# A change to a kernel

A Trainium2 kernel in raw Bass. Each change is traced through the code before it is run; then its result is given, and at the end why.

## The inputs

From the reference program:

~~~python
kernel_name = 'mk_macaron_d1_jaxref_r4_fd6251'
_drawn_inputs = setup_inputs
def setup_inputs(seed: int=0):
    np.random.seed(seed)
    _w = jnp.asarray
    def _L0_attn_setup():
        import jax, jax.numpy as jnp
        import numpy as np
        D_MODEL = 512
        N_HEADS = 16
        SEQ_LEN = 512
        BATCH = 2
        BIAS_MAX = 8.0
        def alibi_bias(n_heads, seq_len, dtype):
            pos = jnp.arange(1 - seq_len, 1, dtype=dtype)
            m = jnp.arange(1, n_heads + 1, dtype=dtype) * (BIAS_MAX / n_heads)
            slopes = 1.0 / 2.0 ** m
            return pos[None, :] * slopes[:, None]
        key = jax.random.key(seed)
        k1, k2, k3 = jax.random.split(key, 3)
        s = 1.0 / np.sqrt(D_MODEL)
        x = jax.random.normal(k1, (BATCH, SEQ_LEN, D_MODEL), dtype=jnp.float32)
        Wqkv = jax.random.normal(k2, (3 * D_MODEL, D_MODEL), dtype=jnp.float32) * s
        b_qkv = jnp.zeros((3 * D_MODEL,), dtype=jnp.float32)
        Wout = jax.random.normal(k3, (D_MODEL, D_MODEL), dtype=jnp.float32) * s
        b_out = jnp.zeros((D_MODEL,), dtype=jnp.float32)
        return {'x': x, 'Wqkv': Wqkv, 'b_qkv': b_qkv, 'Wout': Wout, 'b_out': b_out}
    _L0_attn_in = _L0_attn_setup()
    def _L0_ffn_setup():
        import jax, jax.numpy as jnp
        import numpy as np
        B, S, H, I, E, K = (4, 1024, 512, 256, 32, 4)
        key = jax.random.key(seed)
        k1, k2, k3, k4, k5, k6 = jax.random.split(key, 6)
        hidden_states = jax.random.normal(k1, (B, S, H), dtype=jnp.float32)
        topk_idx = jax.random.randint(k2, (B * S, K), 0, E)
        w = jax.random.uniform(k3, (B * S, K), dtype=jnp.float32)
        topk_weight = w / jnp.sum(w, axis=-1, keepdims=True)
        scale = 0.02
        gate_weight = jax.random.normal(k4, (E, I, H), dtype=jnp.float32) * scale
        up_weight = jax.random.normal(k5, (E, I, H), dtype=jnp.float32) * scale
        down_weight = jax.random.normal(k6, (E, H, I), dtype=jnp.float32) * scale
        return {'hidden_states': hidden_states, 'gate_weight': gate_weight, 'up_weight': up_weight, 'down_weight': down_weight, 'topk_idx': topk_idx, 'topk_weight': topk_weight}
    _L0_ffn_in = _L0_ffn_setup()
    _d = {'L0_attn_x': _L0_attn_in['x'], 'L0_attn_Wqkv': _L0_attn_in['Wqkv'], 'L0_attn_b_qkv': _L0_attn_in['b_qkv'], 'L0_attn_Wout': _L0_attn_in['Wout'], 'L0_attn_b_out': _L0_attn_in['b_out'], 'L0_ffn_gate_weight': _L0_ffn_in['gate_weight'], 'L0_ffn_up_weight': _L0_ffn_in['up_weight'], 'L0_ffn_down_weight': _L0_ffn_in['down_weight'], 'L0_ffn_topk_idx': _L0_ffn_in['topk_idx'], 'L0_ffn_topk_weight': _L0_ffn_in['topk_weight']}
    _x0 = _d['L0_attn_x']
    _d['L0_attn_x'] = jax.random.normal(jax.random.fold_in(jax.random.key(seed), 1), (8, 512, 512), dtype=_x0.dtype)
    del _x0
    return _d
def setup_inputs(seed=0):
    import zlib
    import numpy as np
    out = dict(_drawn_inputs(seed))
    spreads = {'L0_attn_b_qkv': (0.0, 0.1), 'L0_attn_b_out': (0.0, 0.1)}
    factors = {'L0_ffn_gate_weight': 3.013,
     'L0_ffn_up_weight': 2.941,
     'L0_ffn_down_weight': 2.949,
     'L0_ffn_topk_weight': 6.257}
    for name, (base, spread) in spreads.items():
        noise = np.random.default_rng([zlib.crc32(name.encode()), seed]).standard_normal(out[name].shape)
        drawn = base * np.exp(spread * noise) if base else spread * noise
        out[name] = jnp.asarray(drawn.astype(out[name].dtype))
    for name, factor in factors.items():
        out[name] = (out[name] * factor).astype(out[name].dtype)
    return out
~~~

## The kernel

This version passes the check below. Parts that the changes do not touch are left out, as marked.

~~~python
from contextlib import ExitStack
import concourse.bass as bass
from concourse import mybir
P = 128
ALU = mybir.AluOpType
ACT = mybir.ActivationFunctionType
AX = mybir.AxisListType
F32 = mybir.dt.float32
F32R = mybir.dt.float32r
BF16 = mybir.dt.bfloat16
I32 = mybir.dt.int32
T, D, E, K, I = 4096, 512, 32, 4, 256
B, S, H, HD = 8, 512, 16, 32
# ... lines 14 to 17 left out
DC = D // P
# ... lines 19 to 21 left out
NS = 4
SLOT0 = 4
EPS = 1e-5
NEG = -1e30
# ... lines 26 to 33 left out
C_ID, C_MQ, C_MK, C_ONE, C_KEEP = 0, P, 2 * P, 3 * P, 4 * P
C_TRI, C_ROW, C_COL, C_END = C_KEEP, C_KEEP + P, C_KEEP + P + 256, C_KEEP + P + 257
# ... lines 36 to 48 left out
def moments(v, spare, st, k):
    v.sem_inc(spare, 1)
    return v.bn_aggr(st[:, k, 6:8], st[:, k, 0:6])
def inverse_deviation(g, spare, done, turn, st, rstd):
    g.sem_inc(spare, 1)
    g.tensor_scalar(rstd[:, 0, :], st[:, :, 7], EPS, None, ALU.add).then_inc(done, 1)
    g.wait_ge(done, turn * 2 + 1)
    g.tensor_tensor(rstd[:, 0, :], rstd[:, 0, :], rstd[:, 1, :], ALU.pow).then_inc(done, 1)
def route(nc, tb, const_d, idx_d, wk_d, x_d, x1_d, xn_d):
    with ExitStack() as c:
        sb = lambda name, shape, dt=F32: c.enter_context(nc.sbuf_tensor(f"r_{name}", shape, dt))
        sem = lambda name: c.enter_context(nc.semaphore(f"r_{name}"))
# ... lines 61 to 71 left out
        prev, ends, nblk, first, last, off = (small[:, n, :] for n in range(6))
# ... lines 73 to 83 left out
        ps_pair = c.enter_context(nc.psum_tensor("r_ps_pair", [P, 2, NB], F32))
        s_in, s_v, s_cnt, s_pre = sem("in"), sem("v"), sem("cnt"), sem("pre")
        s_pos, s_eq, s_valp, s_valc = sem("pos"), sem("eq"), sem("valp"), sem("valc")
        s_mm, s_ln, s_spare, s_spare_g = sem("mm"), sem("ln"), tb["spare"]["v"], tb["spare"]["g"]
# ... lines 88 to 91 left out
        cst, cst_r = tb["cst"], sb("cst", [P, C_END - C_KEEP])
        def routing(column, n):
            return cst_r[:, ds(column - C_KEEP, n)]
        def row(n):
            return routing(C_ROW, n)
        with nc.Block() as block:
            @block.sync
            def _(sp):
                sp.dma_start(cst[:, :], const_d[:, 0:C_KEEP]).then_inc(s_in, 16)
                sp.dma_start(cst_r[:, :], const_d[:, C_KEEP:C_END]).then_inc(s_in, 16)
                sp.dma_start(idx[:, :], idx_d).then_inc(s_in, 16)
                for k in range(4):
                    sp.dma_start(xt[:, k, :], x_d[k * P:(k + 1) * P, :]).then_inc(s_x[k], 16)
                    sp.sem_inc(s_o[k], 16)
# ... lines 106 to 117 left out
            def _(v):
# ... lines 119 to 144 left out
                v.tensor_tensor(weq[:, :, :], tidxf[:, :].unsqueeze(2).to_broadcast([P, NT * K, E]),
                                row(E).unsqueeze(1).to_broadcast([P, NT * K, E]), ALU.is_equal).then_inc(s_weq, 1)
# ... lines 147 to 166 left out
                def chunk(q, h):
# ... lines 168 to 171 left out
                    v.tensor_tensor(eqc[:, h, :, :],
                                    posf[:, 1, ds(q * CH, CH)].unsqueeze(2).to_broadcast([P, CH, NB]),
                                    row(NB).unsqueeze(1).to_broadcast([P, CH, NB]),
# ... lines 175 to 192 left out
                ch.step(v.tensor_scalar(pair[:, 0, :], ps_pair[:, 1, :], float(J), -1.0, ALU.mult, ALU.add))
                ch.step(v.tensor_scalar(pair[:, 1, :], ps_pair[:, 0, :], 0.0, float(FAR), ALU.is_equal, ALU.mult))
                ch.step(v.tensor_tensor(pair[:, 0, :], pair[:, 0, :], ps_pair[:, 0, :], ALU.add))
                ch.step(v.tensor_tensor(pair[:, 0, :], pair[:, 0, :], pair[:, 1, :], ALU.add))
# ... lines 197 to 200 left out
                for h in range(2):
                    ch.step(v.tensor_scalar(trash[:, h:h + 1], routing(C_COL, 1), float(T + h * P), None, ALU.add))
                    ch.step(v.tensor_scalar(ends_of[:, :, h], ends_of[:, :, h], trash[:, h:h + 1], None, ALU.min))
                ch.step(v.tensor_copy(tb["tok"][:, :], pair[:, 0, :]))
                ch.step(v.tensor_tensor(ended[:, :, :], last[0:1, :].unsqueeze(1).to_broadcast([1, NB + 2, E]),
                                        cst_r[0:1, C_ROW - C_KEEP:C_ROW - C_KEEP + NB + 2].unsqueeze(2).to_broadcast([1, NB + 2, E]),
                                        ALU.is_le))
                ch.step(v.tensor_reduce(bt[:, 0, :], ended[:, :, :], AX.X, ALU.add))
# ... lines 209 to 212 left out
                ch.step(v.tensor_tensor_scan(bt[:, 2, :], bt[:, 1, :], bt[:, 1, :], 2.0, ALU.add, ALU.max))
                ch.step(v.tensor_scalar(bt[:, 4, :], cst_r[0:1, C_ROW - C_KEEP:C_ROW - C_KEEP + NB + 2],
                                        float(OB - 1), None, ALU.add))
# ... lines 216 to 218 left out
                ch.step(v.tensor_tensor(bt[:, 4, :], bt[:, 4, :], bt[:, 1, :], ALU.add))
                ch.step(v.tensor_scalar(bt[:, 4, :], bt[:, 4, :], -1.0, 16.0, ALU.add, ALU.mult))
# ... lines 221 to 225 left out
                ch.step(v.tensor_tensor(bt[:, 3, :], bt[:, 3, :], bt[:, 2, :], ALU.add))
                ch.step(v.tensor_scalar(bt[:, 3, :], bt[:, 3, :], float(WROW), float(SLOT0), ALU.mult, ALU.add))
# ... lines 228 to 250 left out
            def _(g):
# ... lines 252 to 259 left out
                ch.step(g.tensor_tensor(wd[:, :, :], part[:, :, 0, :], part[:, :, 1, :], ALU.add))
                ch.step(g.tensor_tensor(wd[:, :, :], wd[:, :, :], part[:, :, 2, :], ALU.add))
                ch.step(g.tensor_tensor(wd[:, :, :], wd[:, :, :], part[:, :, 3, :], ALU.add))
# ... lines 263 to 273 left out
            def _(pe):
                pe.sem_inc(s_mm, 2)
                pe.wait_ge(s_cnt, 1)
                pe.matmul(ps_cnt[:, 0, :], routing(C_TRI, P), cnt[:, :], start=True, stop=True)
                pe.matmul(ps_cnt[:, 1, :], cst[:, C_ONE:C_ONE + P], cnt[:, :], start=True,
                          stop=True).then_inc(s_pre, 1)
                def place(q, h, first, last):
                    pe.wait_ge(s_valp, q + 1)
                    pe.wait_ge(s_valc, q + 1)
                    for j in range(CH):
                        mm = pe.matmul(ps_pair[:, :, :].rearrange("p a n -> p (a n)"), eqp[:, h, j, :],
                                       val[:, h, j, :, :].rearrange("p a n -> p (a n)"),
                                       start=(first and j == 0), stop=(last and j == CH - 1),
                                       skip_group_check=True)
                    mm.then_inc(s_mm, 1)
# ... lines 289 to 295 left out
def moe(nc, tb, name, w_d, xn_d, x_d):
    with ExitStack() as c:
        sb = lambda n, shape, dt=F32: c.enter_context(nc.sbuf_tensor(f"{name}_{n}", shape, dt))
        ps = lambda n: c.enter_context(nc.psum_tensor(f"{name}_{n}", [P, 2, 512], F32))
        sem = lambda n: c.enter_context(nc.semaphore(f"{name}_{n}"))
# ... lines 301 to 304 left out
        xh, xl = sb("xh", [P, 2, DC, P], F32R), sb("xl", [P, 2, DC, P], F32R)
# ... lines 306 to 316 left out
        s_spare_a, s_spare_v, s_spare_s = (tb["spare"][e] for e in "avs")
# ... lines 318 to 322 left out
        ident = tb["cst"][:, C_ID:C_ID + P]
# ... lines 324 to 339 left out
        with nc.Block() as block:
            @block.sync
            def _(sp):
# ... lines 343 to 347 left out
                def load(b, r, h):
# ... lines 349 to 355 left out
                    with sp.Else():
                        sp.sem_inc(s_raw[h][r], 16)
# ... lines 358 to 364 left out
                def go(b, r):
# ... lines 366 to 368 left out
                    else:
                        want = sp.value_load(blk[0:1, 3, ds(b, 1)], min_val=0, max_val=16 * (NB // OB))
                        sp.wait_ge(s_sca[(r + OB - 1) % OB], want)
                        sp.sem_inc(s_spare_s, 1)
                    if not below(b, 2):
                        sp.wait_ge(s_sca[(r + OB - 2) % OB], landed(b - 2, (r + OB - 2) % OB))
                    sp.sem_inc(s_go, 1)
# ... lines 376 to 391 left out
            def _(g):
# ... lines 393 to 395 left out
                def gather(b, n, fetched):
                    g.wait_ge(s_it, fetched)
                    if not below(b, XB):
                        g.sem_inc(s_spare, 1)
                        g.wait_ge(s_xh, b - (XB - 1))
                    g.sem_inc(s_spare, 1)
                    g.indirect_dma_start(xg[:, n % XB, :], None, xn_d, bass.IndirectOffsetOnAxis(it[:, n:n + 1], 0),
                                         bounds_check=tok_max, oob_is_err=False).then_inc(s_gat[n % XB], 16)
                def scatter(b, n):
                    g.wait_ge(s_ob, b + 1)
                    g.sem_inc(s_spare, 1)
                    g.wait_ge(s_go, b + 1)
                    g.sem_inc(s_spare, 1)
                    g.indirect_dma_start(x_d, bass.IndirectOffsetOnAxis(it[:, n:n + 1], 0), ob[:, n % OB, :], None,
                                         compute_op=ALU.add).then_inc(s_sca[n % OB], 16)
# ... lines 411 to 433 left out
            def _(pe):
                def turn_x(b, j, r):
                    pe.wait_ge(s_gat[r], rounds(b, r) + 16)
                    if not below(b, 2):
                        pe.wait_ge(s_xl, b - 1)
                    for k in range(DC):
                        mm = pe.transpose(psx[:, j, k * P:(k + 1) * P], xg[:, r, k * P:(k + 1) * P], ident)
                    mm.then_inc(s_xt, 1)
                def gate_up(b, j, r, chunks):
                    at = pe.snap(slot[r], min_val=0, max_val=TOP)
# ... lines 444 to 450 left out
                    for k in chunks:
                        cols = ds(at + k * 2 * I, 2 * I)
                        for n, (x, w) in enumerate(((xh, wh), (xh, wl), (xl, wh))):
                            mm = pe.matmul(psg[:, j, :], x[:, j, k, :], w[:, cols],
                                           start=(k == 0 and n == 0), stop=(k == DC - 1 and n == 2))
                    if chunks[-1] == DC - 1:
                        mm.then_inc(s_gu, 1)
                def down(b, j, r):
                    at = pe.snap(slot[r], min_val=0, max_val=TOP)
# ... lines 460 to 463 left out
                    for k in range(IC):
                        cols = ds(at + (GU + k * D), D)
                        for n, (h, w) in enumerate(((hh, wh), (hh, wl), (hl, wh))):
                            mm = pe.matmul(pso[:, j, :], h[:, j, k, :], w[:, cols],
                                           start=(k == 0 and n == 0), stop=(k == IC - 1 and n == 2))
                    mm.then_inc(s_dn, 1)
                def turn_h(b, j):
# ... lines 471 to 473 left out
                    for k in range(IC):
                        mm = pe.transpose(psh[:, j, k * P:(k + 1) * P], hm[:, j, k * P:(k + 1) * P], ident)
                    mm.then_inc(s_ht, 1)
                slot = [pe.alloc_register(f"{name}_slot{r}") for r in range(NS)]
                def find_slot(b, r):
                    pe.reg_load(slot[r], blk[0:1, 2, ds(b, 1)])
                def turn(b, r):
# ... lines 481 to 484 left out
                    if there(b + 1):
                        turn_x(b + 1, 1 - j, (r + 1) % XB)
# ... lines 487 to 490 left out
                turn_x(0, 0, 0)
# ... lines 492 to 496 left out
            def _(a):
# ... lines 498 to 500 left out
                def weights_high(b, r, q):
                    at = a.snap(new[r], min_val=0, max_val=TOP)
                    if q in (0, 2):
                        a.wait_ge(s_raw[q // 2][r], (b - r) * (16 // NS) + 16)
                        a.sem_inc(s_spare_a, 1)
                        if q == 0 and not below(b, NS):
                            a.wait_ge(s_dn, b - (NS - 1))
                            a.sem_inc(s_spare_a, 1)
# ... lines 509 to 514 left out
                def rows_high(b, j, r):
                    e = a.snap(expert, min_val=0, max_val=E - 1)
                    a.wait_ge(s_xt, b + 1)
                    if not below(b, 2):
                        a.wait_ge(s_gu, b - 1)
                    a.activation(wcol[:, r:r + 1], xg[:, r, ds(e + D, 1)], ACT.Copy)
                    a.activation(xh[:, j, :, :], psx[:, j, :].rearrange("p (k n) -> p k n", k=DC),
                                 ACT.Copy).then_inc(s_xh, 1)
# ... lines 523 to 530 left out
                def result(b, j, r):
                    a.wait_ge(s_dn, b + 1)
                    if not below(b, OB):
                        a.sem_inc(s_spare_a, 1)
# ... lines 535 to 543 left out
                def turn(b, r):
# ... lines 545 to 547 left out
                    if there(b + 1):
                        rows_high(b + 1, 1 - j, (r + 1) % XB)
# ... lines 550 to 565 left out
                for b in range(3):
# ... lines 567 to 569 left out
                    if b == 0:
                        find_expert(0)
                        rows_high(0, 0, 0)
# ... lines 573 to 577 left out
            def _(v):
# ... lines 579 to 581 left out
                def weights_low(b, r, q):
                    at = v.snap(new[r], min_val=0, max_val=TOP)
                    v.wait_ge(s_wh[q], b + 1)
                    v.sem_inc(s_spare_v, 1)
# ... lines 586 to 597 left out
                def rows_low(b, j):
                    v.wait_ge(s_xh, b + 1)
                    v.tensor_tensor(xl[:, j, :, :], psx[:, j, :].rearrange("p (k n) -> p k n", k=DC),
# ... lines 601 to 632 left out
                        rows_low(0, 0)
                blocks(v, turn)
                product_low(NB - 1, 1)
def attend(nc, tb, d):
    NG, HG, TB = H // 4, 4, S // P
    CQ = 3 * D
# ... lines 639 to 645 stand in the diff
        for g in range(NG):
            if not (last and g >= 2):
                found += [("q", g), ("k", g)]
            if g == 1 and not last:
                found += [("x", t) for t in range(TB)]
            if g == 3 and not last:
                found += [("v", t) for t in range(TB)]
            if not (last and g == 3):
# ... lines 654 to 662 left out
    class Bank:
# ... lines 664 to 668 left out
        def number(self, name, i):
            return self.base + self.order.index((name, i))
        def bank(self, name, i):
            return (self.order.index((name, i)) + (0 if self.first else N0)) % 2
# ... lines 673 to 680 left out
        def freed(self, name, i):
            return self.reads(self.order.index((name, i)) - 1)
        def read(self, name, i):
            return self.reads(self.order.index((name, i)) + 1)
    with ExitStack() as c:
        sb = lambda n, shape, dt=F32: c.enter_context(nc.sbuf_tensor(f"a_{n}", shape, dt))
        ps = lambda n, shape: c.enter_context(nc.psum_tensor(f"a_{n}", shape, F32))
        sem = lambda n: c.enter_context(nc.semaphore(f"a_{n}"))
        cst = tb["cst"]
        ident = cst[:, C_ID:C_ID + P]
# ... lines 691 to 697 stand in the diff
        bias_r, brow = biases[0:H, :, :], biases[32:34, :, :]
        xt = sb("xt", [P, TB, D])
        xn = sb("xn", [P, RX, D])
        free = sb("free", [P, 1])
        xth, xtl = sb("xth", [P, DC, S], F32R), sb("xtl", [P, DC, S], F32R)
        vt = sb("vt", [P, TB, D])
        mx = sb("mx", [P, 2, HG * TB])
        small = sb("small", [34, P], F32R)
        ones2 = small[32:34, :]
        mh, ml = biases[64:64 + HG * TB, 0, 0:P], small[0:HG * TB, :]
        pt = [sb("pt0", [P, HG, S]), sb("pt1", [P, HG, S - P])]
        ct = sb("ct", [P, S])
        cth, ctl = sb("cth", [P, DC, S], F32R), sb("ctl", [P, DC, S], F32R)
        x2 = sb("x2", [P, TB, D])
        st, rstd = sb("st", [P, 2, 4, 8]), sb("rstd", [P, 2, 2, 4])
        s_spare_v, s_spare_g, s_spare_s = (tb["spare"][e] for e in "vgs")
        with ExitStack() as c1:
            bias, ones_r = xt[0:H, 0, :], qk3[0:H, 0, 0, :]
            rows, rows_l, ones = xt[32:33, 1:3, :], xth[32:33, 0:2, :], xt[32:34, 0, 0:P]
            sem1 = lambda n: c1.enter_context(nc.semaphore(f"a_{n}"))
            s_wh, s_wl, s_rows, s_in, s_c, s_bh, s_bl = (sem1(n) for n in ("wh", "wl", "rows", "in", "c", "bh", "bl"))
            s_ld = [sem1(f"ld{r}") for r in range(RY)]
            pieces = [(k, n) for n in range(4) for k in range(DC)]
            half = lambda w, k, n: wqkv[w][:, k, n * D:(n + 1) * D] if n < 3 else wout[w][:, k, :]
            with nc.Block() as block:
                @block.sync
                def _(sp):
                    for i, (k, n) in enumerate(pieces):
# ... lines 726 to 729 left out
                    sp.wait_ge(s_c, 2)
                    for row in (0, 1):
                        for st_, at in ((stq, 3 * HD), (stk, 3 * HD + 2)):
                            sp.dma_start(raw(st_[at + row:at + row + 1, :, :]),
                                         raw(qk3[0:2 * HG, 0, 0, :])).then_inc(s_rows, 16)
# ... lines 735 to 738 left out
                def _(a):
# ... lines 740 to 742 left out
                    for i, (k, n) in enumerate(pieces):
# ... lines 744 to 747 left out
                    a.activation(bqk[:, 0:DC], bqk[:, 0:DC], ACT.Copy, scale=SCALE)
                    a.activation(biases[32:33, :, :], rows, ACT.Copy).then_inc(s_bh, 1)
                @block.vector
                def _(v):
                    for i, (k, n) in enumerate(pieces):
# ... lines 753 to 759 left out
                def _(g):
                    g.memset(ones, 1.0)
                    g.memset(bias_r[:, 1, :].bitcast(F32), 1.0).then_inc(s_c, 1)
                    g.wait_ge(s_c, 1)
                    g.tensor_copy(ones2, ones)
                    g.tensor_copy(ones_r, bias_r[:, 1, :].bitcast(F32)).then_inc(s_c, 1)
                    g.wait_ge(s_c, 2)
                    g.wait_ge(s_in, 48)
# ... lines 768 to 774 stand in the diff
        s_xin = sem("xin")
        s_st, s_mom, s_rd, s_xn = sem("st"), sem("mom"), sem("rd"), sem("xn")
        s_w, s_wfa, s_wfd = sem("w"), sem("wfa"), sem("wfd")
        s_xh, s_qc, s_qh, s_stk = sem("xh"), sem("qc"), sem("qh"), sem("stk")
        s_a, s_am, s_mh, s_mr = sem("a"), sem("am"), sem("mh"), sem("mr")
        s_b, s_e, s_pv = sem("b"), sem("e"), sem("pv")
# ... lines 781 to 786 left out
        with nc.Block() as block:
            @block.sync
            def _(sp):
                def load_x(b):
                    if not (whole(b) and b == 0):
                        sp.wait_ge(s_xn, b * TB)
                    sp.sem_inc(s_spare_s, 1)
                    sp.dma_start(xt[:, :, :], d["x1"][ds(b * S, S), :].rearrange("(t p) n -> p t n", p=P)
                                 ).then_inc(s_xin, 16)
                def stacks(u, g4):
                    slot = (g4 % 2) * HG
# ... lines 798 to 800 left out
                    for j in range(HG):
                        rows = slice(j * HD, (j + 1) * HD)
                        for n, to in enumerate((stq, stk)):
                            sp.dma_start(raw(to[0:3 * HD, slot + j, :]), raw(qk3[rows, n, :, :])).then_inc(s_stk, 16)
                    for r in range(2):
                        sp.dma_start(raw(stk[3 * HD + r:3 * HD + r + 1, slot:slot + HG, :]),
                                     raw(bias_r[g4 * HG:(g4 + 1) * HG, r, :])).then_inc(s_stk, 16)
                def residual(b):
                    if not (whole(b) and b == 0):
                        sp.wait_ge(s_x2o, b * 16)
                        sp.sem_inc(s_spare_s, 1)
                        sp.wait_ge(s_n2, b * TB + 1)
                        sp.sem_inc(s_spare_s, 1)
                    sp.dma_start(x2[:, :, :], d["x1"][ds(b * S, S), :].rearrange("(t p) n -> p t n", p=P)
                                 ).then_inc(s_xr, 16)
                def batch(b):
                    last = whole(b)
                    for g in range(NG):
                        if g == 0 and not last:
                            load_x(b + 1)
                        if not (last and g >= 2):
                            stacks(b * NG + (g + 2), (g + 2) % NG)
# ... lines 823 to 831 left out
            def _(g):
# ... lines 833 to 835 left out
                def split_context(b, g4):
                    u = b * NG + g4
                    g.wait_ge(s_ct, u + 1)
                    g.sem_inc(s_spare_g, 1)
                    g.wait_ge(s_w, b * NU + N0)
                    g.sem_inc(s_spare_g, 1)
                    g.tensor_copy(cth[:, g4, :], ct[:, :]).then_inc(s_cc, 1)
                    g.wait_ge(s_cc, u + 1)
                    g.tensor_tensor(ctl[:, g4, :], ct[:, :], cth[:, g4, :].bitcast(F32),
                                    ALU.subtract).then_inc(s_ch, 1)
                def outputs(b):
                    at = ds(b * S, S)
                    inverse(b, 1, s_mom2, s_rd2)
                    g.wait_ge(s_x2, b + 1)
                    g.sem_inc(s_spare_g, 1)
                    g.dma_start(d["x2"][at, :].rearrange("(t p) n -> p t n", p=P), x2[:, :, :]).then_inc(s_x2o, 16)
                    for t in range(TB):
                        g.wait_ge(s_n2, b * TB + (t + 2))
                        g.sem_inc(s_spare_g, 1)
                        g.dma_start(d["xn"][ds(b * S + t * P, P), 0:D], xn[:, t % RX, :]).then_inc(s_n2o[t % RX], 16)
# ... lines 856 to 864 stand in the diff
                    batch(b)
                batch(B - 1)
                g.wait_ge(s_x2o, 16 * B)
                for r in range(RX):
                    g.wait_ge(s_n2o[r], stored(B, r))
            @block.tensor
            def _(pe):
                def take(bk, name, i):
                    acts, vecs = bk.freed(name, i)
                    for s, n in ((s_wfa, acts), (s_wfd, vecs)):
                        if not (bk.first and n == 0):
                            pe.wait_ge(s, n)
                    return psw[:, bk.bank(name, i), :]
                def product(out, lhs, rhs, chunks, begun=False):
                    for k in chunks:
                        for n, (p, q) in enumerate(((0, 0), (0, 1), (1, 0))):
                            mm = pe.matmul(out, lhs[p](k), rhs[q](k), start=(k == 0 and n == 0 and not begun),
                                           stop=(k == DC - 1 and n == 2))
                    return mm
                def biased(out, which, lhs, rhs):
                    pe.matmul(out, ones2, brow[:, which, :], start=True, stop=False)
                    return product(out, lhs, rhs, range(DC), begun=True)
                def turn_x(bk, nb, t):
                    out = take(bk, "x", t)
                    pe.wait_ge(s_xn, nb * TB + (t + 1))
                    for k in range(DC):
                        mm = pe.transpose(out[:, k * P:(k + 1) * P], xn[:, t % RX, k * P:(k + 1) * P], ident)
                    mm.then_inc(s_w, 1)
                def project(out, g4, n, chunks):
                    cols = slice(n * D + g4 * P, n * D + (g4 + 1) * P)
                    return product(out, [lambda k, w=w: w[:, k, cols] for w in wqkv],
                                   [lambda k, x=x: x[:, k, :] for x in (xth, xtl)], chunks)
                def scores_row(u, slot, j, *tiles):
                    h = slot * HG + j
                    for t in tiles:
                        n = j * TB + t
                        if not (below(u, 1) and n < 2):
# ... lines 902 to 910 stand in the diff
                    pe.transpose(out[0:HG * TB, 0:P], mx[:, slot, :], ident).then_inc(s_w, 1)
                def values(bk, tiles):
                    for t in tiles:
                        out = take(bk, "v", t)
                        biased(out, 0, [lambda k, x=x: x[:, k, t * P:(t + 1) * P] for x in (xth, xtl)],
                               [lambda k, w=w: w[:, k, 2 * D:3 * D] for w in wqkv]).then_inc(s_w, 1)
                def output(bk, b):
                    pe.wait_ge(s_ch, b * NG + NG)
                    for t in range(TB):
                        out = take(bk, "o", t)
                        biased(out, 1, [lambda k, x=x: x[:, k, t * P:(t + 1) * P] for x in (cth, ctl)],
                               [lambda k, w=w: w[:, k, :] for w in wout]).then_inc(s_w, 1)
                def context(u, g, kt, part):
                    if part == 0:
                        pe.wait_ge(s_e, u * 16 + (kt * HG + HG + 1))
                        if kt == 0 and not below(u, 1):
                            pe.wait_ge(s_ct, u)
                    for j in range(HG):
                        at = (g * HG + j) * HD
                        mm = pe.matmul((psc, pss)[part][j * HD:(j + 1) * HD, kt * P:S],
                                       cst[:, C_ONE:C_ONE + HD] if part else vt[:, kt, at:at + HD],
                                       pt[kt % 2][:, j, 0:S - kt * P], start=(kt == 0), stop=(kt == TB - 1),
# ... lines 933 to 939 stand in the diff
                        pe.wait_ge(s_wfa, b * TB + TB)
                    for kt in range(TB):
# ... lines 942 to 990 stand in the diff
                pe.sem_inc(s_pv, 1)
                for t in range(TB):
                    turn_x(bk, 0, t)
                pe.wait_ge(s_wfd, TB)
                for g in range(2):
                    for n, name in enumerate("qk"):
                        project(take(bk, name, g), g, n, range(DC)).then_inc(s_w, 1)
                pe.wait_ge(s_stk, STK)
                for j in range(HG):
                    scores_row(0, 0, j, *range(TB))
                turn_maxima(bk, 0, 0, 0)
                values(bk, range(TB))
# ... lines 1003 to 1006 left out
            def _(a):
                def high(bk, u, i, g4, n):
                    name = "qk"[n]
                    a.wait_ge(s_w, bk.number(name, i) + 1)
                    if not below(u, 1):
                        a.wait_ge(s_stk, u * STK)
# ... lines 1013 to 1020 stand in the diff
                                     ACT.Copy).then_inc(s_xh, 1)
                def values(bk):
                    for t in range(TB):
                        a.wait_ge(s_w, bk.number("v", t) + 1)
                        a.activation(vt[:, t, :], psw[:, bk.bank("v", t), :], ACT.Copy).then_inc(s_wfa, 1)
                def probabilities(u, kt):
                    for j in range(HG):
                        n = kt * HG + j
                        a.wait_ge(s_b, u * 16 + (n + 1))
                        if j == 0:
                            a.wait_ge(s_pv, u * 4 + kt)
                        a.activation(pt[kt % 2][:, j, 0:S - kt * P], psb[:, n % 2, 0:S - kt * P],
                                     ACT.Exp).then_inc(s_e, 1)
                def maxima(u, slot):
                    a.wait_ge(s_mh, u * 2 + 2)
                    for r, m in enumerate((mh, ml)):
                        at = 3 * HD + 2 + r
                        a.dma_start(raw(stq[at:at + 1, slot * HG:(slot + 1) * HG, :].rearrange(
                            "a h (t q) -> a (h t) q", q=P)), raw(m)).then_inc(s_mr, 16)
                def batch(b):
                    last, bk = whole(b), Bank(b)
                    for g in range(NG):
                        u = b * NG + g
                        for kt in range(TB):
# ... lines 1045 to 1059 stand in the diff
                maxima(0, 0)
                values(bk)
                with a.Fori(0, B - 1) as b:
                    batch(b)
                batch(B - 1)
            @block.vector
            def _(v):
                def means(b):
                    v.wait_ge(s_xin, b * 16 + 16)
                    for t in range(TB):
                        ins = v.bn_stats(st[:, 0, t, 0:6], xt[:, t, :])
                    ins.then_inc(s_st, 1)
                    v.wait_ge(s_st, b + 1)
                    for t in range(TB):
                        ins = moments(v, s_spare_v, st[:, 0, :, :], t)
                    ins.then_inc(s_mom, 1)
# ... lines 1076 to 1078 left out
                def row(bk, b, t):
                    if t == 0:
                        v.wait_ge(s_rd, b * 2 + 2)
                    if t >= RX:
                        v.wait_ge(s_w, bk.number("x", t - RX) + 1)
                    elif not bk.first:
                        v.wait_ge(s_n2o[t], stored(b - 1, t))
                    normed(xn[:, t % RX, :], xt[:, t, :], 0, t).then_inc(s_xn, 1)
                def row_low(bk, b, t):
                    v.wait_ge(s_xh, b * TB + (t + 1))
                    at = slice(t * P, (t + 1) * P)
                    v.tensor_tensor(xtl[:, :, at], psw[:, bk.bank("x", t), :].rearrange("p (k n) -> p k n", k=DC),
                                    xth[:, :, at].bitcast(F32), ALU.subtract).then_inc(s_wfd, 1)
                def low(bk, u, i, g4, n):
                    v.wait_ge(s_qc, u * 2 + (n + 1))
                    v.scalar_tensor_tensor(qk3[:, n, 2 - n, :], psw[:, bk.bank("qk"[n], i), :],
                                           bqk[:, n * DC + g4:n * DC + g4 + 1], qk3[:, n, 0, :].bitcast(F32),
                                           ALU.add, ALU.subtract).then_inc(s_wfd, 1)
                    if n:
                        v.memset(free[:, :], 0.0).then_inc(s_qh, 1)
                def maxima(u, slot, j):
# ... lines 1100 to 1107 stand in the diff
                    if not below(u, 1):
                        v.wait_ge(s_mr, u * 32)
                    v.tensor_scalar(mh, src, -1.0, None, ALU.mult).then_inc(s_mh, 1)
                    v.wait_ge(s_mh, u * 2 + 1)
                    v.scalar_tensor_tensor(ml, src, -1.0, mh.bitcast(F32), ALU.mult,
                                           ALU.subtract).then_inc(s_mh, 1)
                    v.wait_ge(s_mh, u * 2 + 2)
                    v.memset(free[:, :], 0.0).then_inc(s_wfd, 1)
                def normalise(u):
                    v.wait_ge(s_pv, u * 4 + 5)
                    if not below(u, 1):
                        v.wait_ge(s_ch, u)
                    v.reciprocal(ct[:, :], pss[:, :]).then_inc(s_rs, 1)
                    v.wait_ge(s_rs, u + 1)
                    v.tensor_tensor(ct[:, :], psc[:, :], ct[:, :], ALU.mult).then_inc(s_ct, 1)
                def output(bk, b):
                    v.wait_ge(s_xr, b * 16 + 16)
                    for t in range(TB + 1):
                        if t < TB:
                            v.wait_ge(s_w, bk.number("o", t) + 1)
                            v.tensor_tensor(x2[:, t, :], psw[:, bk.bank("o", t), :], x2[:, t, :],
                                            ALU.add).then_inc(s_wfd, 1)
                        if t:
                            v.wait_ge(s_wfd, bk.read("o", t - 1)[1])
# ... lines 1132 to 1134 left out
                    for t in range(TB):
                        ins = moments(v, s_spare_v, st[:, 1, :, :], t)
# ... lines 1137 to 1140 left out
                            v.wait_ge(s_n2o[t % RX], stored(b, t % RX) + 16)
                        elif whole(b):
                            v.wait_ge(s_n2o[t], stored(b, t))
                        normed(xn[:, t % RX, :], x2[:, t, :], 1, t).then_inc(s_n2, 1)
                def batch(b):
                    last, bk = whole(b), Bank(b)
                    for g in range(NG):
# ... lines 1148 to 1171 stand in the diff
                    output(bk, b)
                bk = Bank(None)
                v.sem_inc(s_n2, 1)
                means(0)
                for t in range(TB + 2):
                    if t >= 2:
                        row_low(bk, 0, t - 2)
                    if t < TB:
                        row(bk, 0, t)
                for u in range(2):
                    for n in range(2):
                        low(bk, u, u, u, n)
                for j in range(HG):
                    maxima(0, 0, j)
# ... lines 1186 to 1198 left out
def macaron(nc, x, idx, wk, w, wqkv, bqk, bvo, wout, const, bias, out):
    with ExitStack() as c:
        sb = lambda n, shape, dt=F32: c.enter_context(nc.sbuf_tensor(n, shape, dt))
        tb = {"cst": sb("cst", [P, C_KEEP]),
              "tok": sb("tok", [P, NB], I32),
              "blk": sb("blk", [1, 4, NB + 2], I32)}
        tb["spare"] = {e: c.enter_context(nc.semaphore(f"spare_{e}")) for e in "vags"}
# ... lines 1206 to 1214 left out
def constants():
    import numpy as np
    c, r = np.zeros((P, C_END), np.float32), np.arange(P)
    c[:, C_ID:C_ID + P] = np.eye(P)
    c[:, C_MQ:C_MQ + P] = np.where(r[None, :] > r[:, None], NEG, 0.0)
    c[:, C_MK:C_MK + P] = np.where(r[:, None] > r[None, :], NEG, 0.0)
# ... lines 1221 to 1225 left out
def alibi():
# ... lines 1227 to 1229 left out
    return (np.arange(1 - S, 1, dtype=np.float32)[None, :] * slopes[:, None]).astype(np.float32)
def kernel(L0_attn_x, L0_attn_Wqkv, L0_attn_b_qkv, L0_attn_Wout, L0_attn_b_out, L0_ffn_gate_weight,
# ... lines 1232 to 1237 left out
    gu = np.concatenate([turned(L0_ffn_gate_weight, DC), turned(L0_ffn_up_weight, DC)], -1)
    gu = gu.transpose(0, 2, 1, 3).reshape(E, P, GU)
    dn = turned(L0_ffn_down_weight, IC).transpose(0, 2, 1, 3).reshape(E, P, IC * D)
    chunked = lambda a: np.asarray(a).T.reshape(DC, P, -1).transpose(1, 0, 2)
    b_qkv = np.asarray(L0_attn_b_qkv)
    arrays = {
# ... lines 1244 to 1248 left out
        "bqk_in": put(b_qkv[:2 * D].reshape(2 * DC, P).T),
# ... lines 1250 to 1260 left out
    return r.results[0]["out"].reshape(B, S, D)
~~~

## The check

Each version is built for the chip and then run in the instruction-level simulator with its race detector on. The run must end, and the outputs must be finite and agree with the reference within bounds. A version can fail by a data race, a semaphore race, a deadlock, NaN or inf, wrong values, a read of memory that it has not written, or a refusal by the build. The simulator fills memory that was never written with NaN and refuses most reads of bytes that still belong to an earlier tile. The race detector takes semaphore waits and drains, with what follows from them, as order. Queue order serves between TensorE's matmuls and transposes, except in the row-tile case below; on another engine it does not order a compute instruction's write after an earlier compute instruction's read, whatever the distance. It also counts as data races, when nothing orders them, two engines on one PSUM bank and 32-partition quadrant, reads included; two matmuls from different row tiles of one tiling mode into one bank and quadrant; and two Pool instructions in which different Q7 cores both read or both write the same 16 partitions, the cores being counted from each operand's start partition. A wait on an engine's compute instruction covers its earlier compute instructions. Most reads of SBUF or PSUM bytes last written under another tensor's name are refused, padding included.

## Change 1, to the kernel above

~~~diff
--- before.py
+++ after.py
@@ -639,7 +639,7 @@
     STK = 16 * (2 * HG + 2)
     SCALE = float(HD) ** -0.5
     RX = TB
-    A_AT = [range(8, 16), range(6, 16), range(4, 16), range(4, 16)]
+    X_AT = {8: 0, 10: 1, 14: 2}
     RY = TB
     def uses(last):
         found = []
@@ -691,7 +691,7 @@
         wqkv = [sb(f"wqkv_{n}", [P, DC, CQ], F32R) for n in "hl"]
         wout = [sb(f"wout_{n}", [P, DC, D], F32R) for n in "hl"]
         bqk = sb("bqk", [P, 2 * DC])
-        masks = sb("masks", [P, 3, P], BF16)
+        masks, causal = sb("masks", [P, 2, P], BF16), cst[:, C_MQ:C_MK + P].bitcast(BF16)
         stq, stk = sb("stq", [KROWS, 2 * HG, S], F32R), sb("stk", [KROWS, 2 * HG, S], F32R)
         qk3 = sb("qk3", [P, 2, 3, S], F32R)
         biases = sb("biases", [64 + HG * TB, 2, S], F32R)
@@ -768,7 +768,11 @@
                     g.tensor_copy(bias_r[:, 0, :], bias).then_inc(s_c, 1)
                     g.wait_ge(s_c, 3)
                     g.tensor_tensor(bias_r[:, 1, :], bias, bias_r[:, 0, :].bitcast(F32), ALU.subtract)
-                    g.tensor_copy(masks[:, :, :], cst[:, C_ID:C_ID + 3 * P].rearrange("p (m n) -> p m n", m=3))
+                    g.tensor_copy(masks[:, 0, :], ident)
+                    g.tensor_copy(masks[:, 1, :], cst[:, C_MK:C_MK + P])
+                    g.tensor_copy(causal[:, S - P:S], cst[:, C_MQ:C_MQ + P]).then_inc(s_c, 1)
+                    g.wait_ge(s_c, 4)
+                    g.memset(causal[:, 0:S - P], 0.0)
                     g.memset(rstd[:, :, 1, :], -0.5)
         psa, psb, psw = ps("psa", [P, 2, S]), ps("psb", [P, 2, S]), ps("psw", [P, 2, S])
         psc, pss = ps("psc", [P, S]), ps("pss", [P, S])
@@ -856,9 +860,11 @@
                 def batch(b):
                     last = whole(b)
                     for g4 in range(NG):
+                        if g4:
+                            split_context(b, g4 - 1)
                         if g4 == 1 and not last:
                             inverse(b + 1, 0, s_mom, s_rd)
-                        split_context(b, g4)
+                    split_context(b, NG - 1)
                     outputs(b)
                 inverse(0, 0, s_mom, s_rd)
                 with g.Fori(0, B - 1) as b:
@@ -902,9 +908,7 @@
                             pe.wait_ge(s_am, u * 16 + (n - 1))
                         out = psa[:, t % 2, 0:(t + 1) * P]
                         pe.matmul(out, stq[0:3 * HD + 2, h, t * P:(t + 1) * P], stk[0:3 * HD + 2, h, 0:(t + 1) * P],
-                                  start=True, stop=False)
-                        pe.matmul(psa[:, t % 2, t * P:(t + 1) * P], masks[:, 0, :], masks[:, 1, :],
-                                  start=False, stop=True).then_inc(s_a, 1)
+                                  start=True, stop=True).then_inc(s_a, 1)
                 def turn_maxima(bk, u, i, slot):
                     out = take(bk, "m", i)
                     pe.wait_ge(s_am, u * 16 + 16)
@@ -933,7 +937,7 @@
                                        skip_group_check=True)
                     if part == 1:
                         mm.then_inc(s_pv, 1)
-                def attention(bk, b, g, qk_on, a_on):
+                def attention(bk, b, g, a_on, x_on):
                     u = b * NG + g
                     pe.wait_ge(s_mr, u * 32 + 32)
                     if g == 0:
@@ -942,49 +946,37 @@
                         for j in range(HG):
                             n, h = kt * HG + j, (g % 2) * HG + j
                             pe.wait_ge(s_e, u * 16 + n)
-                            out = psb[:, n % 2, 0:S - kt * P]
-                            pe.matmul(out, stk[:, h, kt * P:(kt + 1) * P], stq[:, h, kt * P:S],
-                                      start=True, stop=False)
-                            pe.matmul(psb[:, n % 2, 0:P], masks[:, 0, :], masks[:, 2, :],
+                            pe.matmul(psb[:, n % 2, 0:S - kt * P], stk[:, h, kt * P:(kt + 1) * P],
+                                      stq[:, h, kt * P:S], start=True, stop=False)
+                            pe.matmul(psb[:, n % 2, 0:P], masks[:, 0, :], masks[:, 1, :],
                                       start=False, stop=True).then_inc(s_b, 1)
-                            if kt == 0 and qk_on:
-                                if j == 0:
-                                    k_out = take(bk, "k", g)
-                                mm = project(k_out, (g + 2) % NG, 1, (j,))
-                                if j == HG - 1:
-                                    mm.then_inc(s_w, 1)
                             if kt and j % 2:
                                 context(u, g, kt - 1, j // 2)
-                            if a_on and n in A_AT[g]:
-                                if n == A_AT[g][0]:
+                            if a_on:
+                                if n == 0:
                                     pe.wait_ge(s_stk, u * STK + 2 * STK)
-                                i = A_AT[g].index(n)
-                                scores_row(u + 1, (g + 1) % 2, i // TB, i % TB)
+                                scores_row(u + 1, (g + 1) % 2, n // TB, n % TB)
+                            if x_on and n in X_AT:
+                                turn_x(bk, b + 1, X_AT[n])
+                    if x_on:
+                        turn_x(bk, b + 1, TB - 1)
                     for part in (0, 1):
                         context(u, g, TB - 1, part)
                 def batch(b):
                     last, bk = whole(b), Bank(b)
                     for g in range(NG):
                         u = b * NG + g
-                        qk_on, a_on = not (last and g >= 2), not (last and g == 3)
-                        if qk_on:
-                            out = take(bk, "q", g)
-                            if g == 2:
-                                pe.wait_ge(s_wfd, bk.read("x", TB - 1)[1])
-                            project(out, (g + 2) % NG, 0, range(DC)).then_inc(s_w, 1)
-                        attention(bk, b, g, qk_on, a_on)
+                        if not (last and g >= 2):
+                            for n, name in enumerate("qk"):
+                                out = take(bk, name, g)
+                                if g == 2 and n == 0:
+                                    pe.wait_ge(s_wfd, bk.read("x", TB - 1)[1])
+                                project(out, (g + 2) % NG, n, range(DC)).then_inc(s_w, 1)
+                        a_on = not (last and g == 3)
+                        attention(bk, b, g, a_on, g == 1 and not last)
                         if a_on:
                             if g == 3:
-                                values(bk, (0, 1))
-                            for j in range(HG):
-                                scores_row(u + 1, (g + 1) % 2, j,
-                                           *[t for t in range(TB) if j * TB + t >= len(A_AT[g])])
-                                if g == 1 and j and not last:
-                                    turn_x(bk, b + 1, j - 1)
-                                if g == 3 and j < 2:
-                                    values(bk, (2 + j,))
-                            if g == 1 and not last:
-                                turn_x(bk, b + 1, TB - 1)
+                                values(bk, range(TB))
                             turn_maxima(bk, u + 1, g, (g + 1) % 2)
                     output(bk, b)
                 bk = Bank(None)
@@ -1013,8 +1005,8 @@
                     a.activation(qk3[:, n, 0:2 + n:1 + n, :],
                                  psw[:, bk.bank(name, i), :].unsqueeze(1).to_broadcast([P, 2, S]), ACT.Identity,
                                  bias=bqk[:, n * DC + g4:n * DC + g4 + 1]).then_inc(s_qc, 1)
-                def rows_high(bk, b):
-                    for t in range(TB):
+                def rows_high(bk, b, some):
+                    for t in some:
                         a.wait_ge(s_w, bk.number("x", t) + 1)
                         a.activation(xth[:, :, t * P:(t + 1) * P],
                                      psw[:, bk.bank("x", t), :].rearrange("p (k n) -> p k n", k=DC),
@@ -1045,15 +1037,15 @@
                             if kt < 2 and not (last and g >= 2):
                                 high(bk, u + 2, g, (g + 2) % NG, kt)
                             probabilities(u, kt)
-                        if g == 1 and not last:
-                            rows_high(bk, b + 1)
+                            if g == 1 and kt >= 2 and not last:
+                                rows_high(bk, b + 1, range(kt * 2 - 4, kt * 2 - 2))
                         if g == 3 and not last:
                             values(bk)
                         if not (last and g == 3):
                             maxima(u + 1, (g + 1) % 2)
                 bk = Bank(None)
                 a.sem_inc(s_e, 1)
-                rows_high(bk, 0)
+                rows_high(bk, 0, range(TB))
                 for u in range(2):
                     for n in range(2):
                         high(bk, u, u, u, n)
@@ -1100,8 +1092,10 @@
                     for t in range(TB):
                         n = j * TB + t
                         v.wait_ge(s_a, u * 16 + (n + 1))
-                        v.tensor_reduce(mx[:, slot, n:n + 1], psa[:, t % 2, 0:(t + 1) * P], AX.X,
-                                        ALU.max).then_inc(s_am, 1)
+                        v.sem_inc(s_spare_v, 1)
+                        v.tensor_tensor_reduce(psa[:, t % 2, 0:(t + 1) * P], psa[:, t % 2, 0:(t + 1) * P],
+                                               causal[:, S - (t + 1) * P:S], 1.0, 3 * NEG, ALU.add, ALU.max,
+                                               mx[:, slot, n:n + 1]).then_inc(s_am, 1)
                 def negated(bk, u, i):
                     src = psw[0:HG * TB, bk.bank("m", i), 0:P]
                     v.wait_ge(s_w, bk.number("m", i) + 1)
@@ -1148,24 +1142,22 @@
                         u = b * NG + g
                         if not (last and g >= 2):
                             low(bk, u + 2, g, (g + 2) % NG, 0)
-                        if not (last and g >= 2):
-                            low(bk, u + 2, g, (g + 2) % NG, 1)
-                        if g == 1 and not last:
-                            means(b + 1)
-                        if last and g == 3:
+                        if not (last and g == 3):
+                            for j in range(HG):
+                                maxima(u + 1, (g + 1) % 2, j)
+                                if j == 0 and not (last and g >= 2):
+                                    low(bk, u + 2, g, (g + 2) % NG, 1)
+                                if g == 0 and j == 1 and not last:
+                                    means(b + 1)
+                                if g == 1 and not last:
+                                    for t in (2 * (j % 2), 2 * (j % 2) + 1):
+                                        if j < 2:
+                                            row(bk, b + 1, t)
+                                        else:
+                                            row_low(bk, b + 1, t)
+                        if g == 3:
                             normalise(u)
-                        else:
-                            for j in range(HG):
-                                if g == 3 and j == len(A_AT[g]) // TB:
-                                    normalise(u)
-                                maxima(u + 1, (g + 1) % 2, j)
-                                if g == 1 and not last:
-                                    if j >= 2:
-                                        row_low(bk, b + 1, j - 2)
-                                    row(bk, b + 1, j)
-                            if g == 1 and not last:
-                                for t in (2, 3):
-                                    row_low(bk, b + 1, t)
+                        if not (last and g == 3):
                             negated(bk, u + 1, g)
                         if g < 3:
                             normalise(u)
~~~

### Trace

1. Hunks in order.
- `A_AT` gives way to `X_AT = {8: 0, 10: 1, 14: 2}`.
- `masks` shrinks to two planes; `causal` is a bf16 view of `cst` columns 128..383, 512 elements wide.
- Pool setup: two copies into `masks`, a copy into `causal[:, 384:512]`, `s_c` wait 4, a memset of `causal[:, 0:384]`.
- Pool `batch`: `split_context` lags one group.
- `scores_row` loses its mask matmul; `s_a` moves to the score matmul.
- `attention`: k projection leaves; `scores_row` runs at every n; `turn_x` at n = 8, 10, 14 and after the loop.
- PE `batch`: q and k projected first; `values` in one piece.
- `rows_high` is split into tiles (0,1) at kt 2 and (2,3) at kt 3.
- Vector `maxima`: `tensor_tensor_reduce` in place on `psa` with `causal`.
- Vector `batch` reordered; `means(b + 1)` moves to g = 0.

2. Bytes of `causal`, counted per partition of `cst`. The `C_MQ` block is bytes 512..1023 and the `C_MK` block bytes 1024..1535. `causal` element e lies at byte 512 + 2e. So `causal[:, 384:512]` is bytes 1280..1535, the upper half of the `C_MK` block. `causal[:, 0:384]` is bytes 512..1279: all of `C_MQ` and the lower half of `C_MK`. The tensor name remains `cst`, written by the DMA in `route`, so no name rule is broken.

3. The Pool sequence:
 - (a) `g.tensor_copy(masks[:, 0, :], ident)` reads bytes 0..511.
 - (b) `g.tensor_copy(masks[:, 1, :], cst[:, C_MK:C_MK + P])` reads bytes 1024..1535.
 - (c) `g.tensor_copy(causal[:, S - P:S], cst[:, C_MQ:C_MQ + P]).then_inc(s_c, 1)` reads 512..1023 and writes 1280..1535.
 - `g.wait_ge(s_c, 4)`.
 - (d) the memset writes 512..1279.

Does (d) wait for its readers? `s_c` stands at 3 after `g.wait_ge(s_c, 3)`, (c) brings it to 4, and a wait on (c) covers (b) as well. The memset is ordered after both reads.

Does (c) wait for (b)? (c) writes bytes 1280..1535, which (b) reads as columns 64..127 of `C_MK`. (b) carries no increment, and there is neither a wait nor a drain between the two. The check states that on an engine other than TensorE queue order does not order a compute instruction's write after an earlier compute instruction's read, whatever the distance. The Trainium skill, GPSIMD Engine Reference, likewise says that completion of a Pool instruction gates only what waits on its semaphore and does not hold back the next Pool instruction. The pair is an unordered write after read on `cst`, in the setup block, on every schedule.

4. Neighbours of the new Pool copies. All operands start at partition 0 and span 128 partitions, so each Q7 core keeps its own 16 partitions and the cross-core rule is not touched. (a) and (b) write different planes of `masks`. (c) reads and writes disjoint bytes. The other wait on `s_c`, `sp.wait_ge(s_c, 2)`, is followed on Pool by `g.wait_ge(s_c, 2)` before the third increment, and the fourth comes after `g.wait_ge(s_c, 3)`: each increment is serialised.

5. Legality of the new reduce. `in0` and the output are `psa` in fp32, `in1` is SBUF bf16. That is one PSUM tensor input and a 4-byte PSUM write, both within the rules of the Trainium skill, PSUM — Partial Sum Buffer. Shapes: t = 0 gives `causal[:, 384:512]` against 128 columns; t = 3 gives `causal[:, 0:512]` against 512. The mask falls on the last 128 columns, the diagonal tile. `3 * NEG` = -3e30 is finite. The builder's checks for `tensor_tensor_reduce` are not printed.

6. `psa` banks. PE writes bank t % 2 for score n after `s_am >= u*16 + n - 1`, meaning the reduce of n - 2 on the same bank is complete, including its new write. Vector starts after `s_a >= u*16 + n + 1`. At u = 1, n = 0 PE waits for 15, which frees bank 0 (score 14); n = 1 waits for 16, which frees bank 1. Two Vector writes to one bank are chained through PE. The bank has one engine at a time.

7. Order of the `psw` ring. For g = 1 `uses` lists q, k, x0..x3, then the maxima entry in lines left out; PE issues q, k, x0 (n = 8), x1 (10), x2 (14), x3, m. For g = 3: q, k, v0..v3, m. `take` waits until the use two places earlier has been read. This matches the list.

8. A cycle at g = 1, b = 0 (u = 1)? Vector order: low q, maxima j0, low k, row 0, row 1, maxima j1, row 2, row 3, maxima j2, row_low 0, 1, maxima j3, row_low 2, 3, negated, normalise.
 - x0 at n = 8 needs low q and `s_xn >= 5`; row 0 follows maxima j0, which needs scores 0..3, already issued.
 - x1 at n = 10 needs low k, done after j0.
 - x2 at n = 14 needs row_low 0, after maxima j2 (scores up to 11) and `s_xh`. Scalar runs `rows_high` (0,1) after `probabilities(u, 2)`, which needs `s_b` up to n = 11.
 - PE at n = 13 waits for `s_e >= 16 + 13`, which with the initial increment is exp 11; n = 14 needs exp 12, after `rows_high` (0,1), whose x0 and x1 are issued.
 - Score 14 needs `s_am` of score 12, in maxima j3, after row_low 0 and 1, both reachable.
 - x3 needs row_low 1. Scalar's (2,3) follows exp 15; row_low 2 and 3 precede `negated`, and m needs row_low 2.
 
 Every wait has its increment earlier in some stream.

9. Pool against `means`. `row(bk, 1, 0)` waits for `s_rd >= 4`. Pool at g4 = 1 runs `split_context(0, 0)`, needing normalise(0) at the end of Vector's g = 0, then `inverse`, needing `means(1)` from g = 0. Both precede the row. `normalise(u)` waits for `s_ch >= u`: split u - 1 comes at g4 = u, in reach, and u = 3 needs split 2 at g4 = 3. `load_x(1)` is issued at g = 0 ahead of `stacks`, so `s_xin >= 32` arrives. No cycle here.

10. `s_stk` at n = 0: `u*STK + 2*STK` means the stacks of group u + 1, which need high and low from the previous group's turn. Those are finished before this group's attention starts. In the last batch g = 2 skips projections, g = 3 skips scores, and normalise(31) still runs under `if g == 3`. The counts agree across the three engines.

11. `xth` is now overwritten by Scalar during g = 1. Its last readers are the q and k projections of g = 1, which precede `turn_x` on PE, and `a.wait_ge(s_w, bk.number("x", t) + 1)` covers them.

12. Weighing. The reordering in steps 6 to 11 closes on printed waits. Step 3 does not close: copy (c) writes bytes 1280..1535 of `cst` directly after copy (b) reads them, with the new `s_c` wait placed one instruction too late to cover the pair. It lies in the setup block, ahead of all reordered code, and is independent of schedule. Only a build refusal of `tensor_tensor_reduce` would come earlier, and the printed lines give no ground for one. The expected result is a data race.

Verdict before the run: it fails with a data race (chance of passing: 10 in 100).

### Result

The version failed with a data race.

~~~text
RaceCondition: Single-core race (core 0)
WRITE(cst) without proper synchronization with prior op READ(cst) which is Pool instruction #413, but this WRITE is only synchronized with Pool instructions through #410.
Prior Instruction I-5512 :  PL TensorCopy out=[dt.bfloat16@a_masks_set+128:[[256, 128], [1, 128]]] in=[dt.float32@cst_set+256:[[512, 128], [1, 128]]] 
Current Instruction I-5513 :  PL TensorCopy out=[dt.bfloat16@cst_set+640:[[1024, 128], [1, 128]]] in=[dt.float32@cst_set+128:[[512, 128], [1, 128]]]  update:S[a_c]++1
~~~

## Trying a fix

Step 3 found this fault. READ(cst) #413 is copy (b), `in=cst_set+256`; I-5513 is copy (c), writing `cst_set+640`, synchronized only through #410. The repair must give (b) its own `s_c` increment and a wait before (c), moving the memset's wait to 5.

~~~diff
--- before.py
+++ after.py
@@ -770,7 +770,8 @@
                     g.tensor_tensor(bias_r[:, 1, :], bias, bias_r[:, 0, :].bitcast(F32), ALU.subtract)
                     g.tensor_copy(masks[:, 0, :], ident)
-                    g.tensor_copy(masks[:, 1, :], cst[:, C_MK:C_MK + P])
+                    g.tensor_copy(masks[:, 1, :], cst[:, C_MK:C_MK + P]).then_inc(s_c, 1)
+                    g.wait_ge(s_c, 4)
                     g.tensor_copy(causal[:, S - P:S], cst[:, C_MQ:C_MQ + P]).then_inc(s_c, 1)
-                    g.wait_ge(s_c, 4)
+                    g.wait_ge(s_c, 5)
                     g.memset(causal[:, 0:S - P], 0.0)
                     g.memset(rstd[:, :, 1, :], -0.5)
~~~

The wait for 4 puts the upper-half write after copy (b) and everything before it; the wait for 5 keeps the memset after copy (c). Both increments come after the wait for 3, so the printed waits on `s_c` stay unambiguous, and no space is added. The remaining risk is a fault that the setup race hid: the in-place `tensor_tensor_reduce`, or the reordered groups against left-out waits. That leaves a moderate doubt. Chance of passing: 77 in 100.

The patched version passed the check.

The run confirms the repair: with the wait for 4 ahead of copy (c) and the wait for 5 ahead of the memset the check passes, on the simulator and not on a chip. The patch cures the fault with a real order. The doubts about the in-place `tensor_tensor_reduce` and the reordered groups did not come true. An increment on (b) was one way and not, as the try's "must" has it, the only one: the check takes a drain between (b) and (c) as order too.

## Why change 1 failed

The deciding rule is the check's own: off TensorE, queue order does not order a compute instruction's write after an earlier compute instruction's read. Before the change these lines needed no wait, because the Pool setup only read `cst`.

Harm on a chip is unsettled. The Trainium skill, GPSIMD Engine Reference, says that a core starts the next instruction after finishing its share of the previous one, and warns of reads across cores; here each core touches only its own 16 partitions.

The trace in hindsight. Step 3 decided it, on the byte ranges of step 2. Its skill citation concerns reads across Q7 cores; the check's rule carries the finding. The runs settle the doubt of steps 5 and 12: the build accepts `tensor_tensor_reduce`. The patched version keeps the reordering of steps 6 to 11 and passes, so the check finds no race or deadlock in it. Step 7 rested on the left-out maxima entry of `uses` and on the left-out `reads` of `Bank`, and steps 9 and 10 partly on left-out waits (those of `inverse` and `stacks`). Step 12 therefore says too much when it has the reordering close on printed waits.

To carry over. When a change writes into a bitcast view of a tensor that was only read before, convert the view to byte ranges and list every earlier read of those bytes, those on the writing engine included. Each compute instruction's read must be covered by semaphore waits or drains, or what follows from them, ahead of the first write that overlaps it, not only ahead of the last.
